# A change to a kernel

A Trainium2 kernel in raw Bass. Each change is traced through the code before it is run; then its result is given, and at the end why.

## The inputs

From the reference program:

~~~python
kernel_name = 'mk_seq_preln_d2_jaxref_r8_1d0784'
~~~

The reference program's inputs, by name, type and shape:

~~~text
L0_attn_x: float32 [2, 1024, 128]
L0_attn_Wq: float32 [128, 128]
L0_attn_Wk: float32 [128, 128]
L0_attn_Wv: float32 [128, 128]
L0_attn_Wo: float32 [128, 128]
L0_attn_W_gamma: float32 [16]
L0_attn_b_gamma: float32 [16]
L0_attn_W_lambda: float32 [16]
L0_attn_b_lambda: float32 [16]
L0_ffn_router_w: float32 [16, 128]
L0_ffn_bias: float32 [16]
L0_ffn_gate_w: float32 [16, 128, 128]
L0_ffn_up_w: float32 [16, 128, 128]
L0_ffn_down_w: float32 [16, 128, 128]
L0_ffn_sh_gate_w: float32 [128, 256]
L0_ffn_sh_up_w: float32 [128, 256]
L0_ffn_sh_down_w: float32 [256, 128]
L1_attn_A: float32 [128, 128]
L1_attn_B: float32 [128, 128]
L1_attn_C: float32 [128, 128]
L1_attn_gamma: float32 [128]
L1_attn_beta: float32 [128]
L1_ffn_q_w: float32 [128, 128]
L1_ffn_q_b: float32 [128]
L1_ffn_k_w: float32 [128, 64]
L1_ffn_k_b: float32 [64]
L1_ffn_v_w: float32 [128, 64]
L1_ffn_v_b: float32 [64]
L1_ffn_o_w: float32 [128, 128]
L1_ffn_o_b: float32 [128]
L1_ffn_router_w: float32 [128, 8]
L1_ffn_router_b: float32 [8]
L1_ffn_w1: float32 [8, 128, 256]
L1_ffn_b1: float32 [8, 256]
L1_ffn_w2: float32 [8, 256, 128]
L1_ffn_b2: float32 [8, 128]
~~~

## The kernel

This version passes the check below. Parts that the changes do not touch are left out, as marked.

~~~python
from contextlib import ExitStack
import concourse.bass as bass
from concourse import mybir
F32 = mybir.dt.float32
I32 = mybir.dt.int32
F16 = mybir.dt.float16
BF16 = mybir.dt.bfloat16
ALU = mybir.AluOpType
ACT = mybir.ActivationFunctionType
AX = mybir.AxisListType.X
B, T, D = 2, 1024, 128
P = 128
NT = B * T // P
TB = T // P
CH = 512
NC = B * T // CH
H1, DK = 16, 8
E0, NG, TKG, K0, NSH = 16, 4, 2, 4, 2
W0 = E0 + NSH
H3, KPH = 16, 4
LAT = H3 * KPH
E1, TOPK = 8, 2
HG = 4
NHG = H3 // HG
LN_EPS = 1e-5
ZSCALE = 64.0
RSQRT_SEED = float(0x5F3759DF)
class Chain:
    def __init__(self, eng, sem, base=0):
        self.eng, self.sem, self.base, self.n = eng, sem, base, 0
# ... lines 31 to 52 left out
def layer_norm(nc, link, dst, src, stats, small, done, n=NT):
    for i in range(n):
        ins = nc.vector.bn_stats(stats[:, i, :], src[:, i, :])
# ... lines 56 to 60 left out
def build(nc, a, out, stage):
    ctx = ExitStack()
    with ctx:
        def sb(name, shape, dt=F32):
            return ctx.enter_context(nc.sbuf_tensor(name, shape, dt))
        def sem(name):
            return ctx.enter_context(nc.semaphore(name))
        banks = ctx.enter_context(nc.psum_tensor("banks", [P, 8, 512], F32))
        ps = [banks[:, i, :] for i in range(8)]
# ... lines 70 to 72 left out
            "ident": sb("ident", [P, P]), "banks": banks,
# ... lines 74 to 89 left out
            def _(sp):
                o = out.rearrange("b (i p) d -> p (b i) d", p=P)
                for c in range(NC):
                    sp.dma_start(o[:, 4 * c:4 * c + 4, :], m["x"][:, 4 * c:4 * c + 4, :]).then_inc(stored, 16)
                sp.wait_ge(stored, 16 * NC)
def scoped(nc, own):
    def sb(name, shape, dt=F32):
        return own.enter_context(nc.sbuf_tensor(name, shape, dt))
    def sem(name):
        return own.enter_context(nc.semaphore(name))
    return sb, sem
def gated_recurrence(nc, own, a, m, g, ps):
    sb, sem = scoped(nc, own)
    x, xn, xT, stats, small, ident = (m[k] for k in ("x", "xn", "xT", "stats", "small", "ident"))
# ... lines 104 to 117 left out
    S = sb("S", [P, 2, T])
# ... lines 119 to 126 left out
    k_ps, w_done, S_done, qS_done, o_ps = (sem("a_" + n) for n in ("kps", "w", "S", "qS", "o"))
# ... lines 128 to 131 left out
        def _(sp):
            xin = a["x"].rearrange("b (i p) d -> p (b i) d", p=P)
            for c in range(NC):
                sp.dma_start(x[:, 4 * c:4 * c + 4, :], xin[:, 4 * c:4 * c + 4, :]).then_inc(g["ld_x"][c], 16)
            for k, name in enumerate(("W_gamma", "b_gamma", "W_lambda", "b_lambda")):
                src = a[name].rearrange("(o h) -> o h", o=1)
                sp.dma_start(par[:, k, :], src.broadcast_to([P, H1])).then_inc(ld_p, 16)
        @block.scalar
        def _(act):
            act.dma_start(ident[:], a["ident"]).then_inc(g["ld_id"], 16)
            for k, name in enumerate(("WkT", "WqT", "WvT")):
                act.dma_start(wT[:, (1, 0, 2)[k], :], a[name]).then_inc(ld_w, 16)
            wo = a["WoT"].rearrange("(h j) e -> h j e", j=DK)
            for v in range(DK):
                act.dma_start(wo_rep[v:P:DK, :, :], wo).then_inc(ld_o, 16)
            for c in range(NC):
                act.wait_ge(xT_ps, 4 * c + 4)
                nc.scalar.copy(xT[:, CH * c:CH * c + CH], ps[c][:]).then_inc(xT_done, 1)
            for c in range(NC):
                act.wait_ge(kt_ps, 4 * c + 4)
                nc.scalar.activation(ksq[:, 4 * c:4 * c + 4, :].rearrange("p i d -> p (i d)"), ps[c][:],
                                     ACT.Square).then_inc(ksq_done, 1)
            for c in range(NC):
                for k, dst in enumerate((qT, vT)):
                    act.wait_ge(proj, 2 * c + k + 1)
                    nc.scalar.copy(dst[:, CH * c:CH * c + CH], ps[4 + (2 * c + k) % 4][:]).then_inc(proj_out, 1)
            act.wait_ge(z_done, 1)
            nc.scalar.activation(gat[:, 0:2].rearrange("p k i h -> p (k i h)"),
                                 gat[:, 0:2].rearrange("p k i h -> p (k i h)"), ACT.Tanh, scale=0.5).then_inc(th_done, 1)
            act.wait_ge(gate_done, 1)
            nc.scalar.copy(rho_x[:].rearrange("p i (h v) -> p (i h) v", v=DK), spread(gat[:, 2])).then_inc(rho_spread, 1)
            for c in range(NC):
                act.wait_ge(exp_ps, 2 * c + 1)
                nc.scalar.copy(rhoE[:, CH * c:CH * c + CH], ps[2 * (c % 2)][:]).then_inc(rho_out, 1)
        @block.gpsimd
        def _(pool):
            pool.wait_ge(ld_w, 48)
            for j in range(DK):
                src = wT[:, 1, j::DK].rearrange("p (h o) -> p h o", o=1).broadcast_to([P, H1, DK])
                nc.gpsimd.tensor_copy(wk_rep[:, j, :].rearrange("p (h v) -> p h v", v=DK), src).then_inc(rep, 1)
            for b in range(B):
                for j in range(DK):
                    n = DK * b + j
                    pool.wait_ge(S_done, n + 1)
                    if n >= 2:
                        pool.wait_ge(o_ps, n - 1)
                    if n == 0:
                        pool.wait_ge(proj_out, 2 * NC)
                    nc.gpsimd.tensor_tensor(qS[:, n % 2, :], S[:, n % 2, :], qT[:, T * b:T * b + T],
                                            ALU.mult).then_inc(qS_done, 1)
# ... lines 182 to 297 left out
def turn_tiles(nc, eng, ps, src, ident, ready, turned, first=0):
# ... lines 299 to 302 left out
    sb, sem = scoped(nc, own)
    x, xn, xT, stats, small, ident = (m[k] for k in ("x", "xn", "xT", "stats", "small", "ident"))
    wt = sb("b_wt", [P, 2, 3, D])
    rw = sb("b_rw", [P, E0])
    bias = sb("b_bias", [P, E0])
# ... lines 308 to 326 left out
        def _(sp):
            sp.dma_start(rw[:], a["router0"]).then_inc(ld_c, 16)
            sp.dma_start(bias[:], a["bias0"].rearrange("(o e) -> o e", o=1).broadcast_to([P, E0])).then_inc(ld_c, 16)
            sp.dma_start(low_e[:].rearrange("p i j -> p (i j)"),
                         a["low_e"].rearrange("(o e) -> o e", o=1).broadcast_to([P, E0 * E0])).then_inc(ld_c, 16)
            sp.dma_start(low_g[:].rearrange("p i j -> p (i j)"),
                         a["low_g"].rearrange("(o e) -> o e", o=1).broadcast_to([P, NG * NG])).then_inc(ld_c, 16)
            w = a["moe0"].rearrange("(f k) r c -> k f r c", k=2)
            for k in range(2):
                sp.dma_start(wt[:, k].rearrange("p m c -> p (m c)"), w[k, 0]).then_inc(ld_w[k], 16)
            with nc.sync.Fori(1, W0 // 2) as f:
                for k in range(2):
                    sp.wait_ge(y_ps, f * (2 * NC) + (k - 1) * NC)
                    sp.dma_start(wt[:, k].rearrange("p m c -> p (m c)"),
                                 w[k, bass.ds(f, 1)].rearrange("o r c -> r (o c)")).then_inc(ld_w[k], 16)
        @block.scalar
        def _(act):
            for c in range(NC):
                act.wait_ge(xT_ps, 4 * c + 4)
                nc.scalar.copy(xT[:, CH * c:CH * c + CH], ps[c][:]).then_inc(xT_done, 1)
            act.wait_ge(logit, 1)
            nc.scalar.activation(sc[:].rearrange("p i e -> p (i e)"), ps[4][:, 0:NT * E0], ACT.Exp,
                                 scale=-1.0).then_inc(esig, 1)
            nc.scalar.preload_act_table(ACT.Tanh)
            with nc.scalar.Fori(0, W0) as e:
                for c in range(NC):
                    act.wait_ge(h_ps, e * NC + (c + 1))
                    act.wait_ge(hu_done, e * NC + (c + 1))
                    nc.scalar.activation(th[:, c % 2, :], ps[c % 2][:], ACT.Tanh, scale=0.5).then_inc(th_done, 1)
        @block.tensor
        def _(pe):
            turn_tiles(nc, pe, ps, xn, ident, xn_done, xT_ps)
            pe.wait_ge(ld_c, 64)
            pe.wait_ge(xT_done, NC)
            for i in range(NT):
                mm = nc.tensor.matmul(ps[4][:, E0 * i:E0 * i + E0], xT[:, P * i:P * i + P], rw[:], start=True, stop=True)
            mm.then_inc(logit, 1)
            pe.wait_ge(esig, 1)
            def up(k, e, c):
                pe.wait_ge(hu_done, e * NC + (c + 1))
                nc.tensor.matmul(ps[c % 2][:], wt[:, k, 0, :], xT[:, CH * c:CH * c + CH], start=True,
                                 stop=True).then_inc(h_ps, 1)
                nc.tensor.matmul(ps[2 + c % 2][:], wt[:, k, 1, :], xT[:, CH * c:CH * c + CH], start=True,
                                 stop=True).then_inc(u_ps, 1)
            def down(k, e, c):
                pe.wait_ge(hu_done, e * NC + (c + 3))
                pe.wait_ge(acc_done, e * NC + (c + 1))
                for i in range(4):
                    mm = nc.tensor.matmul(ps[4 + c % 2][:, P * i:P * i + P], act_[:, c, P * i:P * i + P],
                                          wt[:, k, 2, :], start=True, stop=True)
                mm.then_inc(y_ps, 1)
                return mm
            with nc.tensor.Fori(0, W0 // 2) as f:
                for k in range(2):
                    e = f * 2 + k
                    pe.wait_ge(ld_w[k], f * 16 + 16)
                    up(k, e, 0)
                    up(k, e, 1)
                    down(k, e, 0)
                    up(k, e, 2)
                    down(k, e, 1)
                    up(k, e, 3)
                    down(k, e, 2)
                    down(k, e, 3)
# ... lines 391 to 462 left out
def gelu_recurrence(nc, own, a, m, g, ps):
    sb, sem = scoped(nc, own)
    x, xn, xT, stats, small, ident = (m[k] for k in ("x", "xn", "xT", "stats", "small", "ident"))
    HALF = 32
    RING = 2 * HALF
# ... lines 468 to 480 left out
    with nc.Block() as block:
        @block.sync
        def _(sp):
            for k, name in enumerate(("AT", "BT", "CT")):
                sp.dma_start(wABC[:, k, :], a[name]).then_inc(ld_w, 16)
            for k, name in enumerate(("gamma", "beta")):
                sp.dma_start(gb[:, k, :], a[name].rearrange("(o e) -> o e", o=1).broadcast_to([P, D])).then_inc(ld_w, 16)
        @block.scalar
        def _(act):
            for c in range(NC):
                act.wait_ge(xT_ps, 4 * c + 4)
                nc.scalar.copy(xT[:, CH * c:CH * c + CH], ps[c][:]).then_inc(xT_done, 1)
            nc.scalar.preload_act_table(ACT.Gelu)
            with nc.scalar.Fori(0, T // RING) as r:
                for s in range(RING):
                    if s % HALF == 0:
                        act.wait_ge(kept, r * 2 + (s // HALF + 1))
                    z = ps[4 + 2 * (s // HALF) + s % 2][:, B * (s % HALF // 2):B * (s % HALF // 2) + B]
                    act.wait_ge(z_ps, r * RING + (s + 1))
                    nc.scalar.activation(h1[:, s, :], z, ACT.Gelu, scale=1.0 / ZSCALE).then_inc(h1_done, 1)
                    nc.scalar.activation(hf[:, s, :], z, ACT.Gelu, scale=1.0 / ZSCALE).then_inc(hf_done, 1)
        @block.gpsimd
        def _(pool):
            nc.gpsimd.memset(hall[:, 0, 0:2], 0.0).then_inc(kept, 2)
            with nc.gpsimd.Fori(0, T // RING) as r:
                for k in range(2):
                    pool.wait_ge(hf_done, r * RING + HALF * (k + 1))
                    nc.gpsimd.tensor_copy(hall[:, :, bass.ds(r * RING + k * HALF, HALF)],
                                          hf[:, HALF * k:HALF * k + HALF, :].rearrange("p t b -> p b t")).then_inc(kept, 1)
        @block.tensor
        def _(pe):
            turn_tiles(nc, pe, ps, xn, ident, xn_done, xT_ps)
            pe.wait_ge(xT_done, NC)
            pe.wait_ge(zero, 2)
            pe.wait_ge(split, 1)
            def inputs(k, par, t0):
                nc.tensor.matmul(ps[4 + 2 * k + par][:, 0:HALF], wABC[:, 1, :], xs[:, bass.ds(t0, HALF // 2, step=2), :],
                                 start=True, stop=True, skip_group_check=True)
            with nc.tensor.Fori(0, T // RING) as r:
                inputs(0, 0, r * RING)
                inputs(0, 1, r * RING + 1)
                for s in range(RING):
                    prev = (s - 1) % RING
                    z = ps[4 + 2 * (s // HALF) + s % 2][:, B * (s % HALF // 2):B * (s % HALF // 2) + B]
                    pe.wait_ge(h1_done, r * RING + (s + 1))
                    nc.tensor.matmul(z, A12[:, 1, :], h1[:, prev, :], start=False, stop=True, skip_group_check=True)
                    nc.tensor.matmul(z, A12[:, 0, :], h1[:, prev, :], start=False, stop=True, skip_group_check=True)
                    pe.wait_ge(h2_done, r * RING + (s + 1))
                    nc.tensor.matmul(z, A12[:, 0, :], h2[:, prev, :], start=False, stop=True,
                                     skip_group_check=True).then_inc(z_ps, 1)
                    if s in (4, 5):
                        inputs(1, s % 2, r * RING + (HALF + s % 2))
            for i in range(NT):
                if i == 0:
                    pe.wait_ge(kept, T // HALF + 2)
                hp = hall[:].rearrange("p b t -> p (b t)")[:, P * i:P * i + P]
                nc.tensor.matmul(ps[i // 4][:, P * (i % 4):P * (i % 4) + P], hp, wABC[:, 2, :],
                                 start=True, stop=True).then_inc(y_ps, 1)
        @block.vector
        def _(ve):
            link = Chain(ve, dve)
            nc.vector.memset(h1[:, RING - 1, :], 0.0).then_inc(h1_done, 1)
            nc.vector.memset(h2[:, RING - 1, :], 0.0).then_inc(h2_done, 1)
            nc.vector.memset(hf[:, RING - 1, :], 0.0).then_inc(zero, 2)
            layer_norm(nc, link, xn, x, stats, small, xn_done)
            ve.wait_ge(ld_w, 80)
            link(nc.vector.tensor_scalar(wABC[:, 0:2], wABC[:, 0:2], ZSCALE, None, ALU.mult))
            link(nc.vector.tensor_copy(A12[:, 0, :], wABC[:, 0, :]))
            link(nc.vector.tensor_copy(A1f[:], A12[:, 0, :]))
            nc.vector.tensor_tensor(A12[:, 1, :], wABC[:, 0, :], A1f[:], ALU.subtract).then_inc(split, 1)
            with nc.vector.Fori(0, T // RING) as r:
                for s in range(RING):
                    ve.wait_ge(hf_done, r * RING + (s + 1))
                    nc.vector.tensor_tensor(h2[:, s, :], hf[:, s, :], h1[:, s, :], ALU.subtract).then_inc(h2_done, 1)
            for i in range(NT):
                ve.wait_ge(y_ps, i + 1 if i % 4 else i + 4)
                ins = nc.vector.bn_stats(stats[:, i, :], ps[i // 4][:, P * (i % 4):P * (i % 4) + P])
            link(ins)
            ln_moments(nc, link, stats, small)
            for i in range(NT):
                ins = nc.vector.tensor_scalar(xn[:, i, :], ps[i // 4][:, P * (i % 4):P * (i % 4) + P],
                                              small[:, 0, i:i + 1], small[:, 1, i:i + 1], ALU.subtract, ALU.mult)
            link(ins)
            whole = lambda k: gb[:, k, :].rearrange("p (o e) -> p o e", o=1).broadcast_to([P, NT, D])
            link(nc.vector.tensor_tensor(xn[:], xn[:], whole(0), ALU.mult))
            link(nc.vector.tensor_tensor(xn[:], xn[:], whole(1), ALU.add))
            link(nc.vector.tensor_tensor(x[:], x[:], xn[:], ALU.add))
def attention_experts(nc, own, a, m, g, ps):
    sb, sem = scoped(nc, own)
# ... lines 570 to 573 left out
PARTS = 3
TERMS = ((0, 0), (0, 1), (1, 0), (1, 1), (0, 2), (2, 0))
MAX_ROW = len(TERMS) * KPH
UNITS = HG * TB
def selections():
    import numpy as np
    sel = np.zeros((2, H3, KPH, NHG, 2, PARTS, HG, 32), np.float32)
# ... lines 581 to 586 left out
def attention(nc, own, a, m, g, ps, mla):
    sb, sem = scoped(nc, own)
    x, xn, xT, stats, small, ident = (m[k] for k in ("x", "xn", "xT", "stats", "small", "ident"))
    banks = m["banks"]
# ... lines 591 to 593 left out
    col = sb("d_col", [P, 3 + HG])
    vb = sb("d_vb", [P, LAT])
    sel = sb("d_sel", [P, NHG, 2, PARTS, P], BF16)
    idb = sb("d_idb", [P, P], BF16)
    qk = sb("d_qk", [P, B * T])
    part = sb("d_part", [P, PARTS, B * T], BF16)
    vall = sb("d_vall", [P, NT, H3, KPH])
    vs = sb("d_vs", [P, TB, HG, 32])
    kall = sb("d_kall", [P, T], BF16)
    km = sb("d_km", [P, HG, T], BF16)
    qs = sb("d_qs", [P, T], BF16)
    qm = sb("d_qm", [P, T], BF16)
    mx = sb("d_mx", [P, 2, TB, HG])
    mtop = sb("d_mtop", [P, 2, TB, HG])
    mrow = sb("d_mrow", [P, TB, HG, 32], BF16)
    NE = 6
    ex = sb("d_ex", [P, NE, T])
    ot = sb("d_ot", [P, T])
    rs = sb("d_rs", [P, TB, HG])
# ... lines 613 to 616 left out
    k_ps, k_out, q_ps, q_out, km_done, vs_done = (sem("d_" + n) for n in ("k_ps", "k_out", "q_ps", "q_out", "km", "vs"))
    s_ps, s_max, m_done, qm_ps, qm_out = (sem("d_" + n) for n in ("s_ps", "smax", "m", "qm_ps", "qm_out"))
    e_ps, e_done, pv, ot_done, ot_ps, ao_done = (sem("d_" + n) for n in ("e_ps", "e", "pv", "ot", "ot_ps", "ao"))
    aoT_ps, aoT_done, mla_ps, fin = (sem("d_" + n) for n in ("aoT_ps", "aoT", "mla_ps", "fin"))
    ready, mdve = sem("d_ready"), sem("d_mdve")
    aov = ao[:].rearrange("p (b s) (g c) -> p b g s c", b=B, g=NHG)
    with nc.Block() as block:
        @block.sync
        def _(sp):
            sp.dma_start(wqk[:], a["wqk"]).then_inc(ld_c, 16)
            sp.dma_start(wv[:], a["wv1"]).then_inc(ld_c, 16)
            sp.dma_start(wo[:], a["wo1"]).then_inc(ld_c, 16)
            sp.dma_start(col[:, 0:1], a["bqk"].rearrange("(p o) -> p o", o=1)).then_inc(ld_c, 16)
            sp.dma_start(col[:, 1:2], a["ob1"].rearrange("(p o) -> p o", o=1)).then_inc(ld_c, 16)
            sp.dma_start(col[:, 2:3 + HG], a["rows"]).then_inc(ld_c, 16)
            sp.dma_start(vb[:], a["vb1"].rearrange("(o e) -> o e", o=1).broadcast_to([P, LAT])).then_inc(ld_c, 16)
            sp.dma_start(sel[:].rearrange("p g s k c -> p (g s k c)"), a["sel"]).then_inc(ld_c, 16)
            sp.dma_start(idb[:], a["identb"]).then_inc(ld_c, 16)
        LOADS = 16 * 9
        @block.scalar
        def _(act):
            for c in range(NC):
                act.wait_ge(xT_ps, 4 * c + 4)
                nc.scalar.copy(xT[:, CH * c:CH * c + CH], ps[c][:]).then_inc(xT_done, 1)
            act.wait_ge(ld_c, LOADS)
            for c in range(NC):
                act.wait_ge(qk_ps, c + 1)
                nc.scalar.activation(qk[:, CH * c:CH * c + CH], ps[4 + c][:], ACT.Identity, bias=col[:, 0:1]).then_inc(qk_done, 1)
            nc.scalar.preload_act_table(ACT.Exp)
            with nc.scalar.Fori(0, B) as b:
                with nc.scalar.Fori(0, NHG) as hg:
                    n = b * NHG + hg
                    for h in range(2):
                        act.wait_ge(k_ps, n * 2 + (h + 1))
                        nc.scalar.activation(kall[:, CH * h:CH * h + CH], ps[h][:], ACT.Identity,
                                             bias=col[:, 2:3]).then_inc(k_out, 1)
                    for h in range(2):
                        act.wait_ge(q_ps, n * 2 + (h + 1))
                        nc.scalar.copy(qs[:, CH * h:CH * h + CH], ps[6 + h][:]).then_inc(q_out, 1)
                    for h in range(2):
                        act.wait_ge(qm_ps, n * 2 + (h + 1))
                        nc.scalar.copy(qm[:, CH * h:CH * h + CH], ps[h][:]).then_inc(qm_out, 1)
                    for u in range(UNITS):
                        act.wait_ge(e_ps, n * UNITS + (u + 1))
                        act.wait_ge(pv, n * UNITS + (u + 1))
                        nc.scalar.activation(ex[:, u % NE, :], banks[:, 2 + 2 * (u % 2):4 + 2 * (u % 2), :].rearrange("p k c -> p (k c)"),
                                             ACT.Exp, scale=0.5).then_inc(e_done, 1)
                    act.wait_ge(pv, n * UNITS + (UNITS + NE))
                    nc.scalar.copy(ot[:], banks[:, 6:8, :].rearrange("p k c -> p (k c)")).then_inc(ot_done, 1)
            for c in range(NC):
                act.wait_ge(aoT_ps, 4 * c + 4)
                nc.scalar.copy(aoT[:, CH * c:CH * c + CH], ps[c][0:LAT, :]).then_inc(aoT_done, 1)
            for c in range(NC):
                act.wait_ge(mla_ps, c + 1)
                nc.scalar.activation(mla[:, CH * c:CH * c + CH], ps[4 + c][:], ACT.Identity, bias=col[:, 1:2]).then_inc(fin, 1)
        @block.gpsimd
        def _(pool):
            nc.gpsimd.memset(vs[:], 1.0).then_inc(vs_done, 1)
            nc.gpsimd.memset(mrow[:].rearrange("p s h c -> p (s h c)"), 0.0).then_inc(ready, 1)
            pool.wait_ge(xn_done, NT)
            nc.gpsimd.tensor_tensor(x[:], x[:], xn[:], ALU.add).then_inc(hs_in, 1)
            pool.wait_ge(v_done, NT // 4)
            pool.wait_ge(vs_done, 1)
            vv = vall[:].rearrange("p (b s) (g h) k -> p b g s (h k)", b=B, g=NHG)
            with nc.gpsimd.Fori(0, B) as b:
                with nc.gpsimd.Fori(0, NHG) as hg:
                    n = b * NHG + hg
                    pool.wait_ge(pv, n * UNITS + NE)
                    for h in range(HG):
                        src = vv[:, bass.ds(b, 1), bass.ds(hg, 1), :, KPH * h:KPH * h + KPH]
                        ins = nc.gpsimd.tensor_copy(vs[:, :, h, 0:KPH], src.rearrange("p a c s k -> p (a c s) k"))
                    ins.then_inc(vs_done, 1)
        @block.tensor
        def _(pe):
            turn_tiles(nc, pe, ps, xn, ident, xn_done, xT_ps)
            pe.wait_ge(ld_c, LOADS)
            for c in range(NC):
                pe.wait_ge(xT_done, c + 1)
                nc.tensor.matmul(ps[4 + c][:], wqk[:], xT[:, CH * c:CH * c + CH], start=True, stop=True).then_inc(qk_ps, 1)
            for i in range(NT):
                nc.tensor.matmul(ps[i // 8][:, LAT * (i % 8):LAT * (i % 8) + LAT], xT[:, P * i:P * i + P], wv[:],
                                 start=True, stop=True).then_inc(v_ps, 1)
            pe.wait_ge(v_done, NT // 4)
            pe.wait_ge(split, 1)
            pe.wait_ge(ready, 1)
            def select(bank, hg, side, b, h, stop):
                for k in range(PARTS):
                    mm = nc.tensor.matmul(bank[:], sel[:, bass.ds(hg, 1), side, k, :].rearrange("p o c -> p (o c)"),
                                          part[:, k, bass.ds(b * T + CH * h, CH)],
                                          start=(k == 0), stop=(k == PARTS - 1 and stop), skip_group_check=True)
                return mm
            with nc.tensor.Fori(0, B) as b:
                with nc.tensor.Fori(0, NHG) as hg:
                    n = b * NHG + hg
                    pe.wait_ge(ao_done, n + 1)
                    for h in range(2):
                        select(ps[h], hg, 1, b, h, True).then_inc(k_ps, 1)
                    pe.wait_ge(ot_done, n + 1)
                    for h in range(2):
                        select(ps[6 + h], hg, 0, b, h, True).then_inc(q_ps, 1)
                    pe.wait_ge(k_out, n * 2 + 2)
                    pe.wait_ge(q_out, n * 2 + 2)
                    for u in range(UNITS):
                        st, hh = u // HG, u % HG
                        if st == 0:
                            pe.wait_ge(km_done, n * HG + (hh + 1))
                        for h in range(2):
                            if 2 * u + h >= 2:
                                pe.wait_ge(s_max, n * (2 * UNITS) + (2 * u + h - 1))
                            nc.tensor.matmul(ps[h][:], qs[:, P * st:P * st + P], km[:, hh, CH * h:CH * h + CH],
                                             start=True, stop=True).then_inc(s_ps, 1)
                    pe.wait_ge(s_max, (n + 1) * (2 * UNITS))
                    pe.wait_ge(m_done, n + 1)
                    for h in range(2):
                        select(ps[h], hg, 0, b, h, False)
                        for i in range(4):
                            st = 4 * h + i
                            mm = nc.tensor.matmul(ps[h][:, P * i:P * i + P], mrow[:, st].rearrange("p h c -> p (h c)"), idb[:],
                                                  start=False, stop=True, skip_group_check=True)
                        mm.then_inc(qm_ps, 1)
                    pe.wait_ge(qm_out, n * 2 + 2)
                    pe.wait_ge(vs_done, n + 2)
                    def exps(u):
                        tt, hh = u // HG, u % HG
                        if u >= 2:
                            pe.wait_ge(e_done, n * UNITS + (u - 1))
                        for h in range(2):
                            mm = nc.tensor.matmul(ps[2 + 2 * (u % 2) + h][:], km[:, hh, P * tt:P * tt + P],
                                                  qm[:, CH * h:CH * h + CH], start=True, stop=True)
                        mm.then_inc(e_ps, 1)
                    def values(u):
                        tt, hh = u // HG, u % HG
                        pe.wait_ge(e_done, n * UNITS + (u + 1))
                        for h in range(2):
                            mm = nc.tensor.matmul(ps[6 + h][32 * hh:32 * hh + 32, :], vs[:, tt, hh, :],
                                                  ex[:, u % NE, CH * h:CH * h + CH], start=(tt == 0), stop=(tt == TB - 1),
                                                  tile_position=(0, 32 * hh), skip_group_check=True)
                        mm.then_inc(pv, 1)
                    LAG = 2
                    for u in range(UNITS + LAG):
                        if u < UNITS:
                            exps(u)
                        if u >= LAG:
                            values(u - LAG)
                    pe.wait_ge(ot_done, n + 2)
                    for i in range(TB):
                        mm = nc.tensor.transpose(ps[i // 4][:, P * (i % 4):P * (i % 4) + P], ot[:, P * i:P * i + P], ident[:])
                    mm.then_inc(ot_ps, 1)
            pe.wait_ge(ao_done, B * NHG + 1)
            for i in range(NT):
                nc.tensor.transpose(ps[i // 4][0:LAT, P * (i % 4):P * (i % 4) + P], ao[:, i, :], ident[:]).then_inc(aoT_ps, 1)
            for c in range(NC):
                pe.wait_ge(aoT_done, c + 1)
                nc.tensor.matmul(ps[4 + c][:], wo[:], aoT[:, CH * c:CH * c + CH], start=True, stop=True).then_inc(mla_ps, 1)
        @block.vector
        def _(ve):
            link = Chain(ve, dve)
            nc.vector.memset(rs[:], 0.0).then_inc(pv, NE)
            nc.vector.memset(ot[:, 0:2], 0.0).then_inc(ot_done, 1)
            nc.vector.memset(ao[:, 0, 0:2], 0.0).then_inc(ao_done, 1)
            layer_norm(nc, link, xn, x, stats, small, xn_done)
            ve.wait_ge(qk_done, NC)
            for k in range(PARTS):
                link(nc.vector.tensor_copy(part[:, k, :], qk[:]))
                if k < PARTS - 1:
                    link(nc.vector.tensor_tensor(qk[:], qk[:], part[:, k, :], ALU.subtract))
            nc.vector.memset(mx[:], 0.0).then_inc(split, 1)
            ve.wait_ge(ld_c, LOADS)
            for c in range(NT // 4):
# ... lines 786 to 788 left out
                                        vb[:].rearrange("p (o e) -> p o e", o=1).broadcast_to([P, 4, LAT]),
                                        ALU.add).then_inc(v_done, 1)
            NM = 6
            with nc.vector.Fori(0, B) as b:
                with nc.vector.Fori(0, NHG) as hg:
                    n = b * NHG + hg
                    ve.wait_ge(k_out, n * 2 + 2)
                    for hh in range(HG):
                        nc.vector.tensor_scalar(km[:, hh, :], kall[:], col[:, 3 + hh:4 + hh], None, ALU.mult).then_inc(km_done, 1)
                    for u in range(UNITS):
                        for h in range(2):
                            ve.wait_ge(s_ps, n * (2 * UNITS) + (2 * u + h + 1))
                            nc.vector.tensor_reduce(mx[:, h, u // HG, u % HG:u % HG + 1], ps[h][:], AX, ALU.max).then_inc(s_max, 1)
                    ve.wait_ge(s_max, (n + 1) * (2 * UNITS))
                    mlink = Chain(ve, mdve, n * NM)
                    mlink(nc.vector.tensor_tensor(mtop[:, 0], mx[:, 0], mx[:, 1], ALU.max))
                    mlink(nc.vector.tensor_scalar(mtop[:, 0], mtop[:, 0], -1.0, None, ALU.mult))
                    for k in range(PARTS):
                        at = mrow[:, :, :, MAX_ROW + k]
                        if k < PARTS - 1:
                            mlink(nc.vector.tensor_copy(at, mtop[:, 0]))
                            mlink(nc.vector.tensor_tensor(mtop[:, 0], mtop[:, 0], at, ALU.subtract))
                        else:
                            nc.vector.tensor_copy(at, mtop[:, 0]).then_inc(m_done, 1)
                    assert mlink.n == NM
                    ve.wait_ge(ot_ps, n + 1)
                    for h in range(2):
                        o = ps[h][:].rearrange("p (s q c) -> p s q c", s=4, q=HG)
                        ins = nc.vector.reciprocal(rs[:, 4 * h:4 * h + 4, :], o[:, :, :, KPH])
                    ins.then_inc(fin, 1)
                    ve.wait_ge(fin, n + 1)
                    for h in range(2):
                        o = ps[h][:].rearrange("p (s q c) -> p s q c", s=4, q=HG)
                        for q in range(HG):
                            dst = aov[:, bass.ds(b, 1), bass.ds(hg, 1), 4 * h:4 * h + 4, KPH * q:KPH * q + KPH]
                            ins = nc.vector.tensor_tensor(dst.rearrange("p a c s k -> p (a c s) k"), o[:, :, q, 0:KPH],
                                                          rs[:, 4 * h:4 * h + 4, q:q + 1].broadcast_to([P, 4, KPH]), ALU.mult)
                    ins.then_inc(ao_done, 1)
def gelu_experts(nc, own, a, m, g, ps, mla):
    sb, sem = scoped(nc, own)
    x, ident = m["x"], m["ident"]
# ... lines 830 to 847 left out
    with nc.Block() as block:
        @block.sync
        def _(sp):
            w = a["moe1"].rearrange("(f k) r c -> k f r c", k=2)
            for k in range(2):
                sp.dma_start(wt[:, k].rearrange("p m c -> p (m c)"), w[k, 0]).then_inc(ld_w[k], 16)
            for dst, src in ((rw[:], a["router1"]), (b1[:], a["b1T"]), (b2[:], a["b2"]),
                             (rb[:], a["rb1"].rearrange("(o e) -> o e", o=1).broadcast_to([P, E1])),
                             (low[:].rearrange("p i j -> p (i j)"),
                              a["low_1"].rearrange("(o e) -> o e", o=1).broadcast_to([P, E1 * E1]))):
                sp.dma_start(dst, src).then_inc(ld_c, 16)
            with nc.sync.Fori(1, E1 // 2) as f:
                for k in range(2):
                    sp.wait_ge(y_ps, f * (2 * NC) + ((k - 1) * NC + 2))
                    sp.dma_start(wt[:, k].rearrange("p m c -> p (m c)"),
                                 w[k, bass.ds(f, 1)].rearrange("o r c -> r (o c)")).then_inc(ld_w[k], 16)
        @block.scalar
        def _(act):
            act.wait_ge(arg, 1)
            nc.scalar.activation(pr[:].rearrange("p i e -> p (i e)"), pr[:].rearrange("p i e -> p (i e)"),
                                 ACT.Exp).then_inc(ex_done, 1)
            for c in range(NC):
                act.wait_ge(cT_ps, 4 * c + 4)
                nc.scalar.copy(combT[:, CH * c:CH * c + CH], ps[4 + c % 2][0:E1, :]).then_inc(cT_done, 1)
            nc.scalar.preload_act_table(ACT.Gelu)
            with nc.scalar.Fori(0, E1 // 2) as f:
              for k in range(2):
                e = f * 2 + k
                nc.scalar.copy(b1e[:, k], b1[:, bass.ds(e * 2, 2)]).then_inc(b_cur, 1)
                act.wait_ge(b_cur, e + 1)
                for c in range(NC):
                    act.wait_ge(y_ps, e * NC + (c + 1))
                    for h in range(2):
                        act.wait_ge(h_ps, e * (2 * NC) + (2 * c + h + 1))
                        nc.scalar.activation(act_[:, c % 2, h, :], ps[2 * (c % 2) + h][:], ACT.Gelu,
                                             bias=b1e[:, k, h:h + 1]).then_inc(act_done, 1)
        @block.tensor
        def _(pe):
# ... lines 886 to 966 left out
_STAGE = 4
def kernel(**inputs):
# ... lines 969 to 973 left out
    arrays = {
# ... lines 975 to 985 left out
        "rows": np.stack([np.tile(np.isin(np.arange(32), MAX_ROW + np.arange(PARTS)), HG)]
# ... lines 987 to 1000 left out
    a = {k: nc.dram_tensor(f"in_{k}", v.shape, mb.dt.from_np(v.dtype), kind="ExternalInput").ap()
         for k, v in arrays.items()}
    out = nc.dram_tensor("out_0_dram", (2, 1024, 128), mb.dt.float32, kind="ExternalOutput").ap()
# ... lines 1004 to 1007 left out
~~~

## The check

Each version is built for the chip and then run in the instruction-level simulator with its race detector on. The run must end, and the outputs must be finite and agree with the reference within bounds. A version can fail by a data race, a semaphore race, a deadlock, NaN or inf, wrong values, a read of memory that it has not written, or a refusal by the build. The simulator fills memory that was never written with NaN and refuses most reads of bytes that still belong to an earlier tile.

## Change 1, to the kernel above

~~~diff
--- before.py
+++ after.py
@@ -574,6 +574,8 @@
 PARTS = 3
 TERMS = ((0, 0), (0, 1), (1, 0), (1, 1), (0, 2), (2, 0))
 MAX_ROW = len(TERMS) * KPH
+GROUPS = B * NHG
+K_AT, Q_AT = 1, 3
 UNITS = HG * TB
 def selections():
     import numpy as np
@@ -598,9 +600,9 @@
     qk = sb("d_qk", [P, B * T])
     part = sb("d_part", [P, PARTS, B * T], BF16)
     vall = sb("d_vall", [P, NT, H3, KPH])
-    vs = sb("d_vs", [P, TB, HG, 32])
+    vs = sb("d_vs", [P, 2, TB, HG, 32])
     kall = sb("d_kall", [P, T], BF16)
-    km = sb("d_km", [P, HG, T], BF16)
+    km = sb("d_km", [P, 2, HG, T], BF16)
     qs = sb("d_qs", [P, T], BF16)
     qm = sb("d_qm", [P, T], BF16)
     mx = sb("d_mx", [P, 2, TB, HG])
@@ -618,7 +620,7 @@
     s_ps, s_max, m_done, qm_ps, qm_out = (sem("d_" + n) for n in ("s_ps", "smax", "m", "qm_ps", "qm_out"))
     e_ps, e_done, pv, ot_done, ot_ps, ao_done = (sem("d_" + n) for n in ("e_ps", "e", "pv", "ot", "ot_ps", "ao"))
     aoT_ps, aoT_done, mla_ps, fin = (sem("d_" + n) for n in ("aoT_ps", "aoT", "mla_ps", "fin"))
-    ready, mdve = sem("d_ready"), sem("d_mdve")
+    ready, mdve, rs_done = sem("d_ready"), sem("d_mdve"), sem("d_rs")
     aov = ao[:].rearrange("p (b s) (g c) -> p b g s c", b=B, g=NHG)
     with nc.Block() as block:
         @block.sync
@@ -643,26 +645,37 @@
                 act.wait_ge(qk_ps, c + 1)
                 nc.scalar.activation(qk[:, CH * c:CH * c + CH], ps[4 + c][:], ACT.Identity, bias=col[:, 0:1]).then_inc(qk_done, 1)
             nc.scalar.preload_act_table(ACT.Exp)
-            with nc.scalar.Fori(0, B) as b:
-                with nc.scalar.Fori(0, NHG) as hg:
-                    n = b * NHG + hg
-                    for h in range(2):
-                        act.wait_ge(k_ps, n * 2 + (h + 1))
-                        nc.scalar.activation(kall[:, CH * h:CH * h + CH], ps[h][:], ACT.Identity,
-                                             bias=col[:, 2:3]).then_inc(k_out, 1)
-                    for h in range(2):
-                        act.wait_ge(q_ps, n * 2 + (h + 1))
-                        nc.scalar.copy(qs[:, CH * h:CH * h + CH], ps[6 + h][:]).then_inc(q_out, 1)
-                    for h in range(2):
-                        act.wait_ge(qm_ps, n * 2 + (h + 1))
-                        nc.scalar.copy(qm[:, CH * h:CH * h + CH], ps[h][:]).then_inc(qm_out, 1)
-                    for u in range(UNITS):
-                        act.wait_ge(e_ps, n * UNITS + (u + 1))
-                        act.wait_ge(pv, n * UNITS + (u + 1))
-                        nc.scalar.activation(ex[:, u % NE, :], banks[:, 2 + 2 * (u % 2):4 + 2 * (u % 2), :].rearrange("p k c -> p (k c)"),
-                                             ACT.Exp, scale=0.5).then_inc(e_done, 1)
-                    act.wait_ge(pv, n * UNITS + (UNITS + NE))
-                    nc.scalar.copy(ot[:], banks[:, 6:8, :].rearrange("p k c -> p (k c)")).then_inc(ot_done, 1)
+            def k_rows(n):
+                for h in range(2):
+                    act.wait_ge(k_ps, n * 2 + (h + 1))
+                    nc.scalar.activation(kall[:, CH * h:CH * h + CH], ps[h][:], ACT.Identity,
+                                         bias=col[:, 2:3]).then_inc(k_out, 1)
+            def q_rows(n, dst, made, taken):
+                for h in range(2):
+                    act.wait_ge(made, n * 2 + (h + 1))
+                    nc.scalar.copy(dst[:, CH * h:CH * h + CH], ps[h][:]).then_inc(taken, 1)
+            def group(n, more):
+                for u in range(UNITS):
+                    act.wait_ge(e_ps, n * UNITS + (u + 1))
+                    act.wait_ge(pv, n * UNITS + (u + 1))
+                    nc.scalar.activation(ex[:, (u % NE), :], banks[:, 2 + 2 * (u % 2):4 + 2 * (u % 2), :].rearrange("p k c -> p (k c)"),
+                                         ACT.Exp, scale=0.5).then_inc(e_done, 1)
+                    if more and u == K_AT + 1:
+                        k_rows(n + 1)
+                    if more and u == Q_AT + 1:
+                        q_rows(n + 1, qs, q_ps, q_out)
+                act.wait_ge(pv, n * UNITS + (UNITS + NE))
+                nc.scalar.copy(ot[:], banks[:, 6:8, :].rearrange("p k c -> p (k c)")).then_inc(ot_done, 1)
+                if more:
+                    q_rows(n + 1, qm, qm_ps, qm_out)
+            k_rows(0)
+            q_rows(0, qs, q_ps, q_out)
+            q_rows(0, qm, qm_ps, qm_out)
+            with nc.scalar.Fori(0, GROUPS // 2 - 1) as f:
+                for k in range(2):
+                    group(f * 2 + k, True)
+            group(GROUPS - 2, True)
+            group(GROUPS - 1, False)
             for c in range(NC):
                 act.wait_ge(aoT_ps, 4 * c + 4)
                 nc.scalar.copy(aoT[:, CH * c:CH * c + CH], ps[c][0:LAT, :]).then_inc(aoT_done, 1)
@@ -679,13 +692,14 @@
             pool.wait_ge(vs_done, 1)
             vv = vall[:].rearrange("p (b s) (g h) k -> p b g s (h k)", b=B, g=NHG)
             with nc.gpsimd.Fori(0, B) as b:
-                with nc.gpsimd.Fori(0, NHG) as hg:
-                    n = b * NHG + hg
-                    pool.wait_ge(pv, n * UNITS + NE)
-                    for h in range(HG):
-                        src = vv[:, bass.ds(b, 1), bass.ds(hg, 1), :, KPH * h:KPH * h + KPH]
-                        ins = nc.gpsimd.tensor_copy(vs[:, :, h, 0:KPH], src.rearrange("p a c s k -> p (a c s) k"))
-                    ins.then_inc(vs_done, 1)
+                with nc.gpsimd.Fori(0, NHG // 2) as hp:
+                    for k in range(2):
+                        n = b * NHG + hp * 2 + k
+                        pool.wait_ge(ot_done, n + 1)
+                        for h in range(HG):
+                            src = vv[:, bass.ds(b, 1), bass.ds(hp * 2 + k, 1), :, KPH * h:KPH * h + KPH]
+                            ins = nc.gpsimd.tensor_copy(vs[:, k, :, h, 0:KPH], src.rearrange("p a c s k -> p (a c s) k"))
+                        ins.then_inc(vs_done, 1)
         @block.tensor
         def _(pe):
             turn_tiles(nc, pe, ps, xn, ident, xn_done, xT_ps)
@@ -705,63 +719,92 @@
                                           part[:, k, bass.ds(b * T + CH * h, CH)],
                                           start=(k == 0), stop=(k == PARTS - 1 and stop), skip_group_check=True)
                 return mm
-            with nc.tensor.Fori(0, B) as b:
-                with nc.tensor.Fori(0, NHG) as hg:
-                    n = b * NHG + hg
+            def k_select(n):
+                if not isinstance(n, int) or n:
+                    pe.wait_ge(ao_done, n)
+                for h in range(2):
+                    select(ps[h], n % NHG, 1, n // NHG, h, True).then_inc(k_ps, 1)
+            def q_select(n):
+                pe.wait_ge(k_out, n * 2 + 2)
+                for h in range(2):
+                    select(ps[h], n % NHG, 0, n // NHG, h, True).then_inc(q_ps, 1)
+            def scores(n, k, u):
+                st, hh = u // HG, u % HG
+                if u == 0:
+                    pe.wait_ge(q_out, n * 2 + 2)
+                if st == 0:
+                    pe.wait_ge(km_done, n * HG + (hh + 1))
+                for h in range(2):
+                    if 2 * u + h >= 2:
+                        pe.wait_ge(s_max, n * (2 * UNITS) + (2 * u + h - 1))
+                    nc.tensor.matmul(ps[h][:], qs[:, P * st:P * st + P], km[:, k, hh, CH * h:CH * h + CH],
+                                     start=True, stop=True).then_inc(s_ps, 1)
+            def q_and_max(n):
+                pe.wait_ge(m_done, n + 1)
+                for h in range(2):
+                    select(ps[h], n % NHG, 0, n // NHG, h, False)
+                    for i in range(4):
+                        st = 4 * h + i
+                        mm = nc.tensor.matmul(ps[h][:, P * i:P * i + P], mrow[:, st].rearrange("p h c -> p (h c)"), idb[:],
+                                              start=False, stop=True, skip_group_check=True)
+                    mm.then_inc(qm_ps, 1)
+                pe.wait_ge(qm_out, n * 2 + 2)
+            def exps(n, k, u):
+                tt, hh = u // HG, u % HG
+                if u >= 2:
+                    pe.wait_ge(e_done, n * UNITS + (u - 1))
+                for h in range(2):
+                    mm = nc.tensor.matmul(ps[2 + 2 * (u % 2) + h][:], km[:, k, hh, P * tt:P * tt + P],
+                                          qm[:, CH * h:CH * h + CH], start=True, stop=True)
+                mm.then_inc(e_ps, 1)
+            def values(n, k, u):
+                tt, hh = u // HG, u % HG
+                pe.wait_ge(e_done, n * UNITS + (u + 1))
+                for h in range(2):
+                    mm = nc.tensor.matmul(ps[6 + h][32 * hh:32 * hh + 32, :], vs[:, k, tt, hh, :],
+                                          ex[:, u % NE, CH * h:CH * h + CH], start=(tt == 0), stop=(tt == TB - 1),
+                                          tile_position=(0, 32 * hh), skip_group_check=True)
+                mm.then_inc(pv, 1)
+            LAG = 2
+            def group(n, k, more):
+                pe.wait_ge(vs_done, n + 2)
+                if more:
+                    done = 0
+                for u in range(UNITS + LAG):
+                    if u < UNITS:
+                        exps(n, k, u)
+                    if u >= LAG:
+                        if u == LAG:
+                            pe.wait_ge(ot_done, n + 2)
+                        values(n, k, u - LAG)
+                    if more:
+                        if u == K_AT:
+                            k_select(n + 1)
+                        if u == Q_AT:
+                            q_select(n + 1)
+                        if Q_AT < u:
+                            upto = min(UNITS, (u - Q_AT) * UNITS // (UNITS + LAG - 1 - Q_AT))
+                            while done < upto:
+                                scores(n + 1, 1 - k, done)
+                                done += 1
+                if more:
+                    q_and_max(n + 1)
+                else:
                     pe.wait_ge(ao_done, n + 1)
-                    for h in range(2):
-                        select(ps[h], hg, 1, b, h, True).then_inc(k_ps, 1)
-                    pe.wait_ge(ot_done, n + 1)
-                    for h in range(2):
-                        select(ps[6 + h], hg, 0, b, h, True).then_inc(q_ps, 1)
-                    pe.wait_ge(k_out, n * 2 + 2)
-                    pe.wait_ge(q_out, n * 2 + 2)
-                    for u in range(UNITS):
-                        st, hh = u // HG, u % HG
-                        if st == 0:
-                            pe.wait_ge(km_done, n * HG + (hh + 1))
-                        for h in range(2):
-                            if 2 * u + h >= 2:
-                                pe.wait_ge(s_max, n * (2 * UNITS) + (2 * u + h - 1))
-                            nc.tensor.matmul(ps[h][:], qs[:, P * st:P * st + P], km[:, hh, CH * h:CH * h + CH],
-                                             start=True, stop=True).then_inc(s_ps, 1)
-                    pe.wait_ge(s_max, (n + 1) * (2 * UNITS))
-                    pe.wait_ge(m_done, n + 1)
-                    for h in range(2):
-                        select(ps[h], hg, 0, b, h, False)
-                        for i in range(4):
-                            st = 4 * h + i
-                            mm = nc.tensor.matmul(ps[h][:, P * i:P * i + P], mrow[:, st].rearrange("p h c -> p (h c)"), idb[:],
-                                                  start=False, stop=True, skip_group_check=True)
-                        mm.then_inc(qm_ps, 1)
-                    pe.wait_ge(qm_out, n * 2 + 2)
-                    pe.wait_ge(vs_done, n + 2)
-                    def exps(u):
-                        tt, hh = u // HG, u % HG
-                        if u >= 2:
-                            pe.wait_ge(e_done, n * UNITS + (u - 1))
-                        for h in range(2):
-                            mm = nc.tensor.matmul(ps[2 + 2 * (u % 2) + h][:], km[:, hh, P * tt:P * tt + P],
-                                                  qm[:, CH * h:CH * h + CH], start=True, stop=True)
-                        mm.then_inc(e_ps, 1)
-                    def values(u):
-                        tt, hh = u // HG, u % HG
-                        pe.wait_ge(e_done, n * UNITS + (u + 1))
-                        for h in range(2):
-                            mm = nc.tensor.matmul(ps[6 + h][32 * hh:32 * hh + 32, :], vs[:, tt, hh, :],
-                                                  ex[:, u % NE, CH * h:CH * h + CH], start=(tt == 0), stop=(tt == TB - 1),
-                                                  tile_position=(0, 32 * hh), skip_group_check=True)
-                        mm.then_inc(pv, 1)
-                    LAG = 2
-                    for u in range(UNITS + LAG):
-                        if u < UNITS:
-                            exps(u)
-                        if u >= LAG:
-                            values(u - LAG)
-                    pe.wait_ge(ot_done, n + 2)
-                    for i in range(TB):
-                        mm = nc.tensor.transpose(ps[i // 4][:, P * (i % 4):P * (i % 4) + P], ot[:, P * i:P * i + P], ident[:])
-                    mm.then_inc(ot_ps, 1)
+                pe.wait_ge(ot_done, n + 3)
+                for i in range(TB):
+                    mm = nc.tensor.transpose(ps[i // 4][:, P * (i % 4):P * (i % 4) + P], ot[:, P * i:P * i + P], ident[:])
+                mm.then_inc(ot_ps, 1)
+            k_select(0)
+            q_select(0)
+            for u in range(UNITS):
+                scores(0, 0, u)
+            q_and_max(0)
+            with nc.tensor.Fori(0, GROUPS // 2 - 1) as f:
+                for k in range(2):
+                    group(f * 2 + k, k, True)
+            group(GROUPS - 2, 0, True)
+            group(GROUPS - 1, 1, False)
             pe.wait_ge(ao_done, B * NHG + 1)
             for i in range(NT):
                 nc.tensor.transpose(ps[i // 4][0:LAT, P * (i % 4):P * (i % 4) + P], ao[:, i, :], ident[:]).then_inc(aoT_ps, 1)
@@ -772,7 +815,7 @@
         def _(ve):
             link = Chain(ve, dve)
             nc.vector.memset(rs[:], 0.0).then_inc(pv, NE)
-            nc.vector.memset(ot[:, 0:2], 0.0).then_inc(ot_done, 1)
+            nc.vector.memset(ot[:, 0:2], 0.0).then_inc(ot_done, 2)
             nc.vector.memset(ao[:, 0, 0:2], 0.0).then_inc(ao_done, 1)
             layer_norm(nc, link, xn, x, stats, small, xn_done)
             ve.wait_ge(qk_done, NC)
@@ -789,41 +832,48 @@
                                         vb[:].rearrange("p (o e) -> p o e", o=1).broadcast_to([P, 4, LAT]),
                                         ALU.add).then_inc(v_done, 1)
             NM = 6
-            with nc.vector.Fori(0, B) as b:
-                with nc.vector.Fori(0, NHG) as hg:
-                    n = b * NHG + hg
-                    ve.wait_ge(k_out, n * 2 + 2)
-                    for hh in range(HG):
-                        nc.vector.tensor_scalar(km[:, hh, :], kall[:], col[:, 3 + hh:4 + hh], None, ALU.mult).then_inc(km_done, 1)
-                    for u in range(UNITS):
-                        for h in range(2):
-                            ve.wait_ge(s_ps, n * (2 * UNITS) + (2 * u + h + 1))
-                            nc.vector.tensor_reduce(mx[:, h, u // HG, u % HG:u % HG + 1], ps[h][:], AX, ALU.max).then_inc(s_max, 1)
-                    ve.wait_ge(s_max, (n + 1) * (2 * UNITS))
-                    mlink = Chain(ve, mdve, n * NM)
-                    mlink(nc.vector.tensor_tensor(mtop[:, 0], mx[:, 0], mx[:, 1], ALU.max))
-                    mlink(nc.vector.tensor_scalar(mtop[:, 0], mtop[:, 0], -1.0, None, ALU.mult))
-                    for k in range(PARTS):
-                        at = mrow[:, :, :, MAX_ROW + k]
-                        if k < PARTS - 1:
-                            mlink(nc.vector.tensor_copy(at, mtop[:, 0]))
-                            mlink(nc.vector.tensor_tensor(mtop[:, 0], mtop[:, 0], at, ALU.subtract))
-                        else:
-                            nc.vector.tensor_copy(at, mtop[:, 0]).then_inc(m_done, 1)
-                    assert mlink.n == NM
-                    ve.wait_ge(ot_ps, n + 1)
+            def maxima(n, k):
+                ve.wait_ge(k_out, n * 2 + 2)
+                for hh in range(HG):
+                    nc.vector.tensor_scalar(km[:, k, hh, :], kall[:], col[:, 3 + hh:4 + hh], None, ALU.mult).then_inc(km_done, 1)
+                for u in range(UNITS):
                     for h in range(2):
-                        o = ps[h][:].rearrange("p (s q c) -> p s q c", s=4, q=HG)
-                        ins = nc.vector.reciprocal(rs[:, 4 * h:4 * h + 4, :], o[:, :, :, KPH])
-                    ins.then_inc(fin, 1)
-                    ve.wait_ge(fin, n + 1)
-                    for h in range(2):
-                        o = ps[h][:].rearrange("p (s q c) -> p s q c", s=4, q=HG)
-                        for q in range(HG):
-                            dst = aov[:, bass.ds(b, 1), bass.ds(hg, 1), 4 * h:4 * h + 4, KPH * q:KPH * q + KPH]
-                            ins = nc.vector.tensor_tensor(dst.rearrange("p a c s k -> p (a c s) k"), o[:, :, q, 0:KPH],
-                                                          rs[:, 4 * h:4 * h + 4, q:q + 1].broadcast_to([P, 4, KPH]), ALU.mult)
-                    ins.then_inc(ao_done, 1)
+                        ve.wait_ge(s_ps, n * (2 * UNITS) + (2 * u + h + 1))
+                        nc.vector.tensor_reduce(mx[:, h, u // HG, u % HG:u % HG + 1], ps[h][:], AX, ALU.max).then_inc(s_max, 1)
+                ve.wait_ge(s_max, (n + 1) * (2 * UNITS))
+                mlink = Chain(ve, mdve, n * NM)
+                mlink(nc.vector.tensor_tensor(mtop[:, 0], mx[:, 0], mx[:, 1], ALU.max))
+                mlink(nc.vector.tensor_scalar(mtop[:, 0], mtop[:, 0], -1.0, None, ALU.mult))
+                for p in range(PARTS):
+                    at = mrow[:, :, :, MAX_ROW + p]
+                    if p < PARTS - 1:
+                        mlink(nc.vector.tensor_copy(at, mtop[:, 0]))
+                        mlink(nc.vector.tensor_tensor(mtop[:, 0], mtop[:, 0], at, ALU.subtract))
+                    else:
+                        nc.vector.tensor_copy(at, mtop[:, 0]).then_inc(m_done, 1)
+                assert mlink.n == NM
+            def outputs(n):
+                ve.wait_ge(ot_ps, n + 1)
+                for h in range(2):
+                    o = ps[h][:].rearrange("p (s q c) -> p s q c", s=4, q=HG)
+                    ins = nc.vector.reciprocal(rs[:, 4 * h:4 * h + 4, :], o[:, :, :, KPH])
+                ins.then_inc(rs_done, 1)
+                ve.wait_ge(rs_done, n + 1)
+                for h in range(2):
+                    o = ps[h][:].rearrange("p (s q c) -> p s q c", s=4, q=HG)
+                    for q in range(HG):
+                        dst = aov[:, bass.ds(n // NHG, 1), bass.ds(n % NHG, 1), 4 * h:4 * h + 4, KPH * q:KPH * q + KPH]
+                        ins = nc.vector.tensor_tensor(dst.rearrange("p a c s k -> p (a c s) k"), o[:, :, q, 0:KPH],
+                                                      rs[:, 4 * h:4 * h + 4, q:q + 1].broadcast_to([P, 4, KPH]), ALU.mult)
+                ins.then_inc(ao_done, 1)
+            maxima(0, 0)
+            with nc.vector.Fori(0, GROUPS // 2 - 1) as f:
+                for k in range(2):
+                    maxima(f * 2 + (k + 1), 1 - k)
+                    outputs(f * 2 + k)
+            maxima(GROUPS - 1, 1)
+            outputs(GROUPS - 2)
+            outputs(GROUPS - 1)
 def gelu_experts(nc, own, a, m, g, ps, mla):
     sb, sem = scoped(nc, own)
     x, ident = m["x"], m["ident"]
~~~

### Trace

1. The hunks in order.
 - Constants: `GROUPS` = 8, `K_AT, Q_AT` = 1, 3.
 - `vs` and `km` gain a slot axis of 2.
 - A new semaphore `rs_done` replaces the vector engine's use of `fin`.
 - Scalar: k and q evacuations of group n+1 move inside group n's exps, q now from `ps[h]`, and the qm copy follows the `ot` copy.
 - Gpsimd: fills `vs[:, k]`, gated by `ot_done` instead of `pv`.
 - Tensor: k select, q select, scores and q_and_max of n+1 are interleaved into group n. Everything of that side uses banks 0 and 1.
 - Vector: `ot_done` is seeded with 2; the order becomes maxima(n+1), outputs(n).

2. Are the group indices consistent on all engines? Tensor, f = 0..2, k = 0,1: groups 0..5, then 6 and 7. Scalar is the same. Vector: maxima(0), then (maxima 1, outputs 0) to (maxima 6, outputs 5), then maxima 7, outputs 6, outputs 7. Each engine takes 8 of each. Slots: group n uses slot n % 2; `scores(n + 1, 1 - k, done)` and `maxima(f * 2 + (k + 1), 1 - k)` agree; the tail uses 0 and 1 for groups 6 and 7.

3. Does the prologue deadlock? k_select(0) needs no wait and gives `k_ps` 2; scalar gives `k_out` 2; q_select(0) follows, `q_out` 2; vector maxima(0) needs `k_out` 2 and gives `km_done` 4; scores run with `s_max`; `m_done` 1; `qm_ps` 2; scalar's second `q_rows(0, qm, ...)` gives `qm_out` 2. The scalar order k, q, qm matches.

4. Trip of group n. At u=1, `k_select(n + 1)` waits `ao_done` n+1. The seed is 1 and outputs(n-1) makes it n+1; for n=0 the seed alone serves. At u=3 q_select waits `k_out` 2(n+1)+2. Scalar reaches `k_rows` after its exp u=2, which needs `e_ps` 32n+3, issued by tensor at u=2, and `pv` 32n+3, below the 32n+6 already present. It closes without a cycle.

5. At u=4 `upto` = 1*32//30 = 1, so scores(n+1, 0) waits `q_out` 2(n+1)+2. Scalar reaches `q_rows` after exp 4, whose exps(4) precedes the scores in tensor order. Vector is then in maxima(n+1), since outputs(n-1) was required at u=1. A middle trip, u=18: 15*32//30 = 16. The last, u=33: 30*32//30 = 32, so all 32 units are scored.

6. The end of group n: q_and_max(n+1) waits `m_done` n+2, then `qm_out` 2(n+1)+2. Scalar's qm copy stands behind the `ot` copy, which waits `pv` 32n+38 = 6 + 32(n+1), and all values were issued before q_and_max. Transposes wait `ot_done` n+3: seed 2 plus n+1 copies. Vector's outputs(n) then gets `ot_ps` n+1. Group 7 waits `ao_done` 8 (outputs 6) and `ot_done` 10; the final `ao_done` 9 is outputs(7).

7. Are banks 0 and 1 ever rewritten early? k rows: q_select waits `k_out` for both banks. q rows: the first scores wait `q_out`. Scores: count 2u+h-1 covers the preceding read of the same bank. q_and_max: the removed `s_max` wait is covered because vector itself waits `s_max` (n+1)*64 before the chain leading to `m_done`. Transposes: behind `qm_out`. Next k_select: behind `ao_done`. Every link is a full-bank semaphore wait, so no collision of engines in one bank appears.

8. Banks 6 and 7 hold open accumulation groups while selects run. Selects now use `ps[h]`, so their start=True clears only banks 0 and 1. The Trainium skill (PSUM — Partial Sum Buffer) limits the clear to the written bank and quadrants. The first values of group n wait `ot_done` n+2, the copy of group n-1. Initially these banks held qk products, read before `split`, which tensor waits on.

9. Slot `km`: maxima(n+1) overwrites what exps(n-1) read. Its `k_out` comes from `k_ps` of a select issued after all of group n-1's matmuls; the Trainium skill (TensorE: Matmul & The Clock Gate) says matmuls complete in program order. `kall`: k_rows(n+1) overwrites what maxima(n) read; outputs(n-1), behind maxima(n) on vector, gates the select, and for n=0 tensor has already passed `km_done` 4 and `m_done` 1.

10. `qs` is rewritten from `q_ps` of a select after scores(n); `qm` from `qm_ps` after exps(n, 31). `mrow` and `mtop` are rewritten only after `s_ps` of n+1, which tensor issues after q_and_max(n) and its `m_done` wait. None overlaps its old reader.

11. Gpsimd slot `vs`: the fill for group n waits `ot_done` n+1. For n=2 that is 3, the `ot` copy of group 0, itself after `pv` 38. So slot 0's old readers are finished. For n=0,1 the seed 2 passes at once, after the memset wait `vs_done` 1. Tensor waits `vs_done` n+2, that group's fill. Columns past `KPH` in both slots hold 1.0 from `memset(vs[:], 1.0)`. No unwritten read.

12. Could different increments meet an `ot_done` wait? The first scalar increment needs `pv` 38, hence values, hence tensor's wait on `ot_done` 2. The seed is therefore ordered before every scalar increment. `pv` has its seed before vector's layer_norm, and tensor starts only behind `xn_done`.

13. `ex` slots across groups: 32 % 6 = 2, so slot 0 was last used by u=30, while `pv` 32n+1 covers only value 26 of the previous group. Is it unsafe? No: scalar has waited `pv` 32n+6 before copying `ot`, which means all 32. Within the group, waiting 32n+u+1 means value u-6 is done. Banks 2 to 5: exps(u) waits `e_done` of u-2, and values(31) waited the last exp before the next group.

14. `rs`: is the read in outputs(n-1) finished before reciprocal of n? `ot_ps` n+1 follows tensor's `ao_done` n+1, so yes; the tail has `ao_done` 8. `rs_done` rises once per outputs, and the wait is n+1. No printed line waits `fin` any more. `ot` itself: the rewrite waits `pv` increments issued after the old transposes.

15. Legality. `n % NHG` and `n // NHG` on loop expressions are new; n is 1..7, giving 0..3 and 0..1, in bounds. Whether the expression lowering takes them is not shown; the Trainium skill does not say. Gpsimd touches only SBUF. Space grows 4096 + 8192 bytes per partition, small against the printed buffers. Left-out layer_norm and turn_tiles lines are untouched.

16. Weighing: no cycle, no early overwrite and no unwritten read was found. The riskiest new access is k_select(n+1) writing banks 0 and 1 inside group n, closed by `pe.wait_ge(ao_done, n)`. The remaining doubt is the builder's handling of `%` and `//`. The forecast is a pass.

Verdict before the run: it passes the check (chance of passing: 86 in 100).

### Result

The version passed the check.

## Why change 1 passed

A near version failed with a data race:

~~~text
PsumBankConflict: PSUM bank conflict (core 0): PE WRITE(banks) and the earlier DVE READ(banks) both use PSUM bank 0, partitions 0-31, and nothing orders them: the earlier instruction is DVE instruction #2516 and engine PE is only synchronized with DVE instructions through #2510.
Prior Instruction I-6625 : DVE TensorTensor out=[dt.float32@d_ao_set+556:[[1024, 128], [64, 4], [1, 4]]] in=[dt.float32@banks_set+96:[[4096, 128], [128, 4], [1, 4]], dt.float32@d_rs_set+3:[[32, 128], [4, 4], [0, 4]]] op=AluOpType.mult 
[cut]
~~~

From that version to this one:

~~~diff
--- before.py
+++ after.py
@@ -790,4 +790,6 @@
                 if more:
                     q_and_max(n + 1)
+                else:
+                    pe.wait_ge(ao_done, n + 1)
                 pe.wait_ge(ot_done, n + 3)
                 for i in range(TB):
~~~

The easiest place to break was the last group. `outputs` reads `ps[0]` and `ps[1]`, and tensor rewrites both banks in its next use of them. In groups 0 to 6 that use is `k_select(n + 1)`, whose `pe.wait_ge(ao_done, n)` orders it after the previous outputs. `group(GROUPS - 1, 1, False)` calls no `k_select`, so its first writes to banks 0 and 1 are its transposes. The `else` branch protects them: `pe.wait_ge(ao_done, n + 1)` asks for 8 at n = 7, which is the seed of 1 plus outputs 0 to 6. The neighbouring `ot_done` wait follows scalar's copy and says nothing about vector's reads.

The near version lacks only this branch. In its message, output offset 556 = 512 + 32 + 12 is b = 1, hg = 2, q = 3, and input offset 96 is also q = 3. So the DVE multiply belongs to `outputs(6)`, h = 0. The PE write is likely the first transpose of group 7; the message does not print it. The deciding rule comes from the message and from the Trainium skill on PSUM: engines must be kept apart per bank and quadrant.

On a chip. No chip run of this version is shown, and a pass in the simulator leaves that open.

The trace in hindsight. The forecast was right. Step 6 decided it with "Group 7 waits `ao_done` 8 (outputs 6)", though it did not dwell on it; step 14 uses the same count. Step 7 is false in "Transposes: behind `qm_out`": group 7 calls no `q_and_max`, and its protection is the `else` wait. Step 15 is false in "n is 1..7": select and outputs together use n from 0 to 7, still giving 0..3 and 0..1. Step 16 named the `k_select` wait as the main closure, which does not cover the tail. The pass settles the open doubt in step 15: the builder accepts `%` and `//` on the loop expressions.

To carry over. When a software-pipelined loop gets a peeled last group, check which wait guarded each reused PSUM bank in the steps that the tail skips, and that the tail has its own wait with the right count.
